# A change to a kernel

A Trainium2 kernel in raw Bass. Each change is traced through the code before it is run; then its result is given, and at the end why.

## The inputs

The reference program's inputs, by name, type and shape:

~~~text
L0_attn_x: float32 [8, 256, 128]
L0_attn_W_in: float32 [256, 128]
L0_attn_W_conv: float32 [128, 1, 4]
L0_attn_b_conv: float32 [128]
L0_attn_W_xproj: float32 [32, 128]
L0_attn_W_dt: float32 [128, 128]
L0_attn_b_dt: float32 [128]
L0_attn_A_log: float32 [128, 16]
L0_attn_ln_gamma: float32 [128]
L0_attn_ln_beta: float32 [128]
L0_attn_W_out: float32 [128, 128]
L0_attn_b_out: float32 [128]
L0_ffn_gate_w: float32 [8, 128]
L0_ffn_gate_up_w: float32 [8, 1024, 128]
L0_ffn_down_w: float32 [8, 128, 512]
~~~

## The kernel

This version passes the check below. Parts that the changes do not touch are left out, as marked.

~~~python
from contextlib import ExitStack
import concourse.bass as bass
from concourse import mybir
ALU = mybir.AluOpType
ACT = mybir.ActivationFunctionType
AX = mybir.AxisListType
F32 = mybir.dt.float32
F32R = mybir.dt.float32r
BF16 = mybir.dt.bfloat16
I32 = mybir.dt.int32
I16 = mybir.dt.int16
U32 = mybir.dt.uint32
P = 128
B, L, D = 8, 256, 128
T = B * L
C = T // P
GROUPS, GC = 4, C // 4
GT = GC * P
E, F, TOPK = 8, 512, 2
FC = F // P
J = TOPK * C
NT = (T * TOPK - E) // P + E
RING = 3
HEAD = 5
LOOPS = (NT - 1 - HEAD) // RING
GU = 2 * F
WCOLS = GU + FC * D
N = 16
TAPS = 4
PAD = TAPS
BLEN = L + PAD
EPS = 1e-5
BC_PARTS = 3
BCR = BC_PARTS * 2 * N
IN_BANK, Z_BANK, DT_BANK, BC_BANK, DECAY_BANK = 2, 4, 6, 7, 4
Y_BANK = (0, 1, 6, 7)
TURN_BANK = (0, 0, 0)
LOGITS_BANK = (2, 2, 2, 4)
ARRIVALS = 4
DVE_SPLITS = 2
LAG = 4
K_IOTA, K_TRI, K_CENTRE, K_IDENT = 0, P, 2 * P, 3 * P
K_TILE = 4 * P
K_BLOCK = K_TILE + C
K_P = K_BLOCK + J
K_SEL = K_P + 1
K_COLS = K_SEL + 2 * N
V_BCONV, V_BDT, V_GAMMA, V_BETA, V_CONV = 0, 1, 2, 3, 4
V_ALOG = V_CONV + TAPS
V_COLS = V_ALOG + N
M_INX, M_INZ, M_DT, M_OUT, M_BOUT, M_BC = 0, D, 2 * D, 3 * D, 4 * D, 5 * D
M_GATE = M_BC + BCR
M_COLS = M_GATE + E
assert GU == 2 * FC * D
assert HEAD + LOOPS * RING == NT - 1
def past(value):
    return not isinstance(value, int) or value > 0
def tile_steps(engine, step):
    for i in range(1, HEAD):
        step(i, i % RING)
# ... lines 61 to 64 left out
def macaron_block(nc, x_in, experts_in, consts_in, vectors_in, mats_in, out):
    with ExitStack() as ctx:
        def sb(name, shape, dt=F32):
            return ctx.enter_context(nc.sbuf_tensor(name, shape, dt))
        def sem(name):
            return ctx.enter_context(nc.semaphore(name))
        xn_dram = [nc.dram_tensor(f"xn_rows_{l}", (T, D), F32).ap() for l in range(2)]
        y_dram = [nc.dram_tensor(f"expert_rows_{l}", (TOPK * T, D), F32).ap() for l in range(2)]
        ps = ctx.enter_context(nc.psum_tensor("ps", [P, 8, 512], F32))
# ... lines 74 to 76 left out
        ident = consts[:, K_IDENT:K_IDENT + P]
# ... lines 78 to 90 left out
        out_w = sb("out_w", [P, P])
# ... lines 92 to 95 left out
        xn = sb("xn", [P, C, D])
        xnT = sb("xnT", [P, B, BLEN])
        stats = sb("stats", [P, C, 6])
        mv = sb("mv", [P, C, 2])
        var_e = sb("var_e", [P, C])
        rstd = sb("rstd", [P, C])
        yrstd = sb("yrstd", [P, C])
# ... lines 103 to 105 left out
        shared = sb("shared", [P, max(8 * GT, C * E * E + (T // GROUPS) * TOPK + 3 * J * NT // 2)])
# ... lines 107 to 124 left out
        JP = J // GROUPS
# ... lines 126 to 157 left out
        hc = shared[:, 0:4 * GT].rearrange("p (r t) -> p r t", r=4)
        silu = shared[:, 4 * GT:6 * GT].rearrange("p (r t) -> p r t", r=2)
        soft = shared[:, 0:4 * GT]
        c_row = shared[:, 4 * GT:8 * GT].rearrange("p (r t) -> p r t", r=4)
        bc = sb("bc", [P, T], BF16)
        bc_rest = hidden[0:2 * 2 * N, 2, :]
        rings = ring_space[:, 0:6 * GT].rearrange("p (r t) -> p r t", r=6)
        bx, hs = [rings[:, 0], rings[:, 1], gelu, hact], rings[:, 2:6]
        consts_in_s, vectors_in_s, mats_in_s = sem("consts_loaded"), sem("vectors_loaded"), sem("mats_loaded")
        x_loaded = [sem(f"x_loaded_{g}") for g in range(GROUPS)]
        w_loaded = [sem(f"w_loaded_{i}") for i in range(ARRIVALS)]
        w_hi_done, w_lo_by_dve, w_lo_by_pool = sem("w_hi_done"), sem("w_lo_by_dve"), sem("w_lo_by_pool")
        dve_order, act_order, pool_order = sem("dve_order"), sem("act_order"), sem("pool_order")
        consts_ready = sem("consts_ready")
        setup_mm, setup_copied = sem("setup_mm"), sem("setup_copied")
        xnT_padded = sem("xnT_padded")
        var_ready, rstd_ready, shift_ready = sem("var_ready"), sem("rstd_ready"), sem("shift_ready")
        xn_ready = sem("xn_ready")
        xn_turned, xnT_ready = sem("xn_turned"), sem("xnT_ready")
        xn_stored = [sem(f"xn_stored_{g}") for g in range(GROUPS)]
        logits_ready, ldiff_ready, e2_ready = sem("logits_ready"), sem("ldiff_ready"), sem("e2_ready")
        picked_ready, prefix_ready = sem("picked_ready"), sem("prefix_ready")
        onehot_ready, onehot_used = sem("onehot_ready"), sem("onehot_used")
        ids_ready, index_ready = sem("ids_ready"), sem("index_ready")
# ... lines 182 to 195 left out
            sem("dg_ready"), sem("bc_hi_done"), sem("bc_rest_done"), sem("bc_mid_done"), sem("bc_ready"))
        cb_added, decay_padded, delta_ready = sem("cb_added"), sem("decay_padded"), sem("delta_ready")
        pool_delta_ready, pool_dg_ready = sem("pool_delta_ready"), sem("pool_dg_ready")
        b_spread, c_spread, c_copied, decay_ready = sem("b_spread"), sem("c_spread"), sem("c_copied"), sem("decay_ready")
        bx_ready, h_ready, hc_ready, hc_summed = sem("bx_ready"), sem("h_ready"), sem("hc_ready"), sem("hc_summed")
        yT_ready, y_turned, out_done, out_added = sem("yT_ready"), sem("y_turned"), sem("out_done"), sem("out_added")
        yvar_ready, yrstd_ready = sem("yvar_ready"), sem("yrstd_ready")
        stored = sem("stored")
        def spread(ap, axis, shape):
            return ap.unsqueeze(axis).to_broadcast(shape)
        def batch_pair(q):
            return xnT[:, 2 * q:2 * q + 2, PAD:BLEN]
        def grp(g):
            return slice(g * GC, (g + 1) * GC)
        def w_rest(engine, e, done):
            engine.wait_ge(w_hi_done, e + 1)
            come = arrival[e % ARRIVALS]
            engine.tensor_tensor(w_lo[:, e, :], come[:, 0:GU], w_hi[:, e, :].bitcast(F32), ALU.subtract)
            engine.tensor_tensor(w_down[:, e, :, 1, :], come[:, GU:WCOLS].rearrange("p (f d) -> p f d", f=FC),
                                 w_down[:, e, :, 0, :].bitcast(F32), ALU.subtract).then_inc(done, 1)
        block = ctx.enter_context(nc.Block())
        @block.sync
        def _(sp):
            for g in range(GROUPS):
                sp.dma_start(x[:, grp(g), :], x_in[:, grp(g), :]).then_inc(x_loaded[g], 16)
                if g == 0:
                    sp.dma_start(consts[:], consts_in).then_inc(consts_in_s, 16)
            sp.dma_start(mats[:], mats_in).then_inc(mats_in_s, 16)
            sp.dma_start(vectors[:], vectors_in).then_inc(vectors_in_s, 16)
            for e in range(ARRIVALS):
                sp.dma_start(arrival[e], experts_in[:, e, :]).then_inc(w_loaded[e], 16)
            for l in range(2):
                rows = xn_dram[l].rearrange("(c p) d -> p c d", p=P)
                y_rows = y_dram[l].rearrange("(k c p) d -> p k c d", k=TOPK, p=P)
                for g in range(GROUPS):
                    sp.wait_ge(xn_ready, 2 * l * GROUPS + g + 1)
                    sp.dma_start(rows[:, grp(g), :], xn[:, grp(g), :]).then_inc(xn_stored[g], 16)
                if l == 0:
                    for e in range(ARRIVALS, E):
                        before = e - ARRIVALS
                        sp.wait_ge(w_hi_done, before + 1)
                        if before < DVE_SPLITS:
                            sp.wait_ge(w_lo_by_dve, before + 1)
                        else:
                            sp.wait_ge(w_lo_by_pool, before + 1 - DVE_SPLITS)
                        sp.dma_start(arrival[e % ARRIVALS], experts_in[:, e, :]).then_inc(w_loaded[e % ARRIVALS], 16)
                for r in range(RING):
                    sp.wait_ge(scattered[r], 16 * (l + 1) * (NT // RING))
                for g in range(GROUPS):
                    for k in range(TOPK):
                        sp.dma_start(ybuf[g][:, k], y_rows[:, k, grp(g), :]).then_inc(y_loaded[g], 16)
            for g in range(GROUPS):
                sp.wait_ge(x_moved, GROUPS + g + 1)
                sp.dma_start(out[:, grp(g), :], x[:, grp(g), :]).then_inc(stored, 16)
            sp.wait_ge(stored, 16 * GROUPS)
        @block.gpsimd
        def _(pool):
            order = [0]
            def chain(ins):
                order[0] += 1
                ins.then_inc(pool_order, 1)
                pool.wait_ge(pool_order, order[0])
            pool.memset(ones_b[:], 1.0)
            pool.memset(ones_f[:], 1.0)
            pool.memset(picked[:, C, :], 0.0)
            pool.memset(xnT[:, :, 0:PAD], 0.0).then_inc(xnT_padded, 1)
            chain(pool.memset(neg_half[:], -0.5))
            def rsqrt(s, g):
                v = grp(g)
                pool.wait_ge(var_ready, s * GROUPS + g + 1)
                pool.tensor_tensor(rstd[:, v], var_e[:, v], neg_half[:, v], ALU.pow).then_inc(rstd_ready, 1)
            def rsqrt_y(g):
                v = grp(g)
                pool.wait_ge(yvar_ready, g + 1)
                pool.tensor_tensor(yrstd[:, v], var_y[:, v], neg_half[:, v], ALU.pow).then_inc(yrstd_ready, 1)
            def ffn(l):
                t0 = l * NT
                def get(t):
                    r = t % RING
                    if t >= RING:
                        pool.wait_ge(x_turned, t0 + t - RING + 1)
                    pool.indirect_dma_start(
                        out=xg[:, r, :], out_offset=None, in_=xn_dram[l],
                        in_offset=bass.IndirectOffsetOnAxis(ap=get_i[:, t:t + 1].bitcast(U32), axis=0),
                        bounds_check=T - 1, oob_is_err=False).then_inc(gathered[r], 16)
                def put(t):
                    pool.wait_ge(y_ready, t0 + t + 1)
                    pool.indirect_dma_start(
                        out=y_dram[l], in_=ysb[:, t % RING, :], in_offset=None,
                        out_offset=bass.IndirectOffsetOnAxis(ap=put_i[:, t:t + 1].bitcast(U32), axis=0),
                        bounds_check=TOPK * T - 1, oob_is_err=False).then_inc(scattered[t % RING], 16)
                pool.wait_ge(index_ready, l + 1)
                for g in range(GROUPS):
                    pool.wait_ge(xn_stored[g], 16 * (l + 1))
                for t in range(RING):
                    get(t)
                for t in range(RING, NT + RING):
                    if t < NT:
                        get(t)
                    if t >= 2 * RING:
                        put(t - 2 * RING)
                for t in range(NT - RING, NT):
                    put(t)
            def scale_experts(l, g):
                pool.wait_ge(y_loaded[g], 16 * TOPK * (l + 1))
                pool.tensor_tensor(ybuf[g][:, 1], ybuf[g][:, 1],
                                   spread(half_w[:, 1, grp(g)], 2, [P, GC, D]), ALU.mult).then_inc(y_scaled[1], 1)
            def mamba():
                scale_experts(0, 0)
                scale_experts(0, 1)
                rsqrt(1, 0)
                scale_experts(0, 2)
                rsqrt(1, 1)
                scale_experts(0, 3)
                rsqrt(1, 2)
                rsqrt(1, 3)
                pool.wait_ge(setup_copied, 3)
                pool.wait_ge(xn_ready, 2 * GROUPS)
                pool.tensor_tensor(x[:], x[:], spread(out_c[:], 1, [P, C, D]), ALU.add).then_inc(cb_added, 1)
                pool.wait_ge(cb_added, 1)
                for q in range(2, GROUPS):
                    cols = slice(q * GT, (q + 1) * GT)
                    pool.wait_ge(log_done, q + 1)
                    pool.wait_ge(pos_done, q + 1)
                    pool.tensor_tensor(delta[:, cols], delta[:, cols], soft[:, cols], ALU.add
                                       ).then_inc(pool_delta_ready, 1)
                    pool.wait_ge(pool_delta_ready, q - 1)
                    pool.tensor_tensor(gate[:, cols], gate[:, cols], delta[:, cols], ALU.mult).then_inc(pool_dg_ready, 1)
                    pool.wait_ge(pool_dg_ready, q - 1)
                def step(k, n, ring_new):
                    pool.wait_ge(h_ready, k + 1)
                    pool.wait_ge(c_copied, k + 1)
                    if not ring_new:
                        pool.wait_ge(hc_summed, k - 3)
                    pool.tensor_tensor(hc[:, n % 4, :], hs[:, n % 4, :], c_row[:, n % 4, :],
                                       ALU.mult).then_inc(hc_ready, 1)
                for n in range(N):
                    step(n, n, n < 4)
                with pool.Fori(1, GROUPS) as q:
                    for n in range(N):
                        step(q * N + n, n, False)
            for g in range(GROUPS):
                rsqrt(0, g)
            for e in range(DVE_SPLITS, E):
                w_rest(pool, e, w_lo_by_pool)
            ffn(0)
            mamba()
            rsqrt_y(0)
            for g in range(GROUPS):
                if g + 1 < GROUPS:
                    rsqrt_y(g + 1)
                rsqrt(2, g)
            ffn(1)
            for g in range(GROUPS):
                scale_experts(1, g)
        @block.scalar
        def _(act):
            def copy_turned(s, g):
                act.wait_ge(xn_turned, s * GROUPS + g + 1)
                nc.scalar.copy(batch_pair(g), ps[:, TURN_BANK[s] + g % 2, :].rearrange("p (b t) -> p b t", b=2)
                               ).then_inc(xnT_ready, 1)
            order = [0]
            def normalise(s, g):
                act.wait_ge(shift_ready, s // 2 * GROUPS + g + 1)
                if s:
                    act.wait_ge(xn_stored[g], 16)
                for c in range(g * GC, (g + 1) * GC):
                    i = nc.scalar.activation(xn[:, c, :], x[:, c, :], ACT.Identity, bias=shift[:, c:c + 1],
                                             scale=rstd[:, c:c + 1])
                i.then_inc(xn_ready, 1)
            def scale_experts(l, g):
                act.wait_ge(y_loaded[g], 16 * TOPK * (l + 1))
                for c in range(GC):
                    i = nc.scalar.activation(ybuf[g][:, 0, c, :], ybuf[g][:, 0, c, :], ACT.Copy,
                                             scale=half_w[:, 0, g * GC + c:g * GC + c + 1])
                i.then_inc(y_scaled[0], 1)
            def load_table(function, i):
                nc.scalar.activation(table_use[:, i:i + 1], consts[:, 0:1], function)
            def split_weights(e):
                act.wait_ge(w_loaded[e % ARRIVALS], 16 * (e // ARRIVALS + 1))
                come = arrival[e % ARRIVALS]
                nc.scalar.copy(w_hi[:, e, :], come[:, 0:GU])
                nc.scalar.copy(w_down[:, e, :, 0, :], come[:, GU:WCOLS].rearrange("p (f d) -> p f d", f=FC)
                               ).then_inc(w_hi_done, 1)
            def ffn(l):
                t0 = l * NT
                act.wait_ge(ldiff_ready, l + 1)
                nc.scalar.activation(e2[:], ldiff[:], ACT.Exp).then_inc(e2_ready, 1)
                load_table(ACT.Gelu, 2 + l)
                def x_hi(t, r):
                    act.wait_ge(x_turned, t0 + t + 1)
                    if past(t0 + t - RING + 1):
                        act.wait_ge(up_done, t0 + t - RING + 1)
                    nc.scalar.copy(xT_hi[:, r, :], ps[:, 0, 0:P]).then_inc(xT_hi_done, 1)
                def act_gelu(t):
                    act.wait_ge(gate_done, t0 + t + 1)
                    if past(t0 + t):
                        act.wait_ge(hact_done, 2 * (t0 + t))
                    nc.scalar.activation(gelu, ps[:, 1, :], ACT.Gelu).then_inc(gelu_done, 1)
                def h_hi(t, r):
                    act.wait_ge(h_turned, t0 + t + 1)
                    if past(t0 + t - RING + 1):
                        act.wait_ge(down_done, t0 + t - RING + 1)
                    nc.scalar.copy(hT_hi[:, r, :], ps[:, 3, :]).then_inc(hT_hi_done, 1)
                def y_first(t):
                    act.wait_ge(down_done, t0 + t + 1)
                    if past(t0 + t):
                        act.wait_ge(y_ready, t0 + t)
                    nc.scalar.copy(ya[:], ps[:, 4, 0:D]).then_inc(ya_done, 1)
                def step(i, r):
                    if not (isinstance(i, int) and i == NT - 1):
                        x_hi(i + 1, (r + 1) % RING)
                    h_hi(i - 1, (r - 1) % RING)
                    act_gelu(i)
                    if not (isinstance(i, int) and i == 1):
                        y_first(i - 2)
                x_hi(0, 0)
                act_gelu(0)
                x_hi(1, 1)
                tile_steps(act, step)
                h_hi(NT - 1, (NT - 1) % RING)
                y_first(NT - 2)
                y_first(NT - 1)
            def mamba():
# ... lines 420 to 433 left out
                def exp_minus(cols, groups):
                    act.wait_ge(abs_done, groups)
                    nc.scalar.activation(soft[:, cols], soft[:, cols], ACT.Exp, scale=-1.0).then_inc(exp_done, 1)
                load_table(ACT.Silu, 0)
                for g in range(3):
# ... lines 439 to 457 left out
                def decay(q, n):
                    from_delta = delta[:, bass.ds(q * GT, GT)].rearrange("p (b t) -> p b t", b=2)[:, :, 1:L]
                    to = ps[:, DECAY_BANK + n % 2, :].rearrange("p (b t) -> p b t", b=2)[:, :, 1:L]
                    nc.scalar.activation(to, from_delta, ACT.Exp, scale=neg_a[:, n:n + 1]).then_inc(decay_ready, 1)
                def copy_c(k, n, first, ring_new):
                    act.wait_ge(c_spread, k + 1)
                    if not ring_new:
                        act.wait_ge(hc_ready, k - 3)
                    if not first:
                        act.wait_ge(h_ready, k)
                    nc.scalar.copy(c_row[:, n % 4, :], ps[:, 2 + n % 2, :]).then_inc(c_copied, 1)
                act.wait_ge(decay_padded, 1)
                act.wait_ge(delta_ready, 1)
# ... lines 471 to 479 left out
                        copy_c(q * N + n, n, False, False)
                        decay(q + (n + 1) // N, (n + 1) % N)
                for n in range(N):
                    copy_c((GROUPS - 1) * N + n, n, False, False)
                    if n + 1 < N:
                        decay(GROUPS - 1, n + 1)
            for g in range(GROUPS + 1):
                if g < GROUPS:
                    normalise(0, g)
                if g:
                    copy_turned(0, g - 1)
            for e in range(E):
                split_weights(e)
            act.wait_ge(setup_mm, 1)
            nc.scalar.copy(conv_w[:].rearrange("p a b -> p (a b)"), ps[:, 5, :]).then_inc(setup_copied, 1)
            act.wait_ge(setup_mm, 2)
            nc.scalar.copy(out_w[:], ps[:, 6, 0:P]).then_inc(setup_copied, 1)
            nc.scalar.activation(neg_a[:], vectors[:, V_ALOG:V_ALOG + N], ACT.Exp).then_inc(act_order, 1)
            order[0] += 1
            act.wait_ge(act_order, order[0])
            nc.scalar.mul(neg_a[:], neg_a[:], -1.0).then_inc(act_order, 1)
            order[0] += 1
            act.wait_ge(act_order, order[0])
            ffn(0)
            mamba()
            for g in range(GROUPS + 1):
                if g < GROUPS:
                    normalise(2, g)
                if g:
                    copy_turned(2, g - 1)
            ffn(1)
            for g in range(GROUPS):
                scale_experts(1, g)
        @block.tensor
        def _(pe):
            def turn_group(s, g):
                pe.wait_ge(xn_ready, s * GROUPS + g + 1)
                if g >= 2:
                    pe.wait_ge(xnT_ready, s * GROUPS + g - 1)
                for c in range(GC):
                    t = pe.transpose(ps[:, TURN_BANK[s] + g % 2, c * P:(c + 1) * P], xn[:, g * GC + c, :], ident)
                t.then_inc(xn_turned, 1)
            gu_hi, gu_lo = (w[:].rearrange("p e w -> p (e w)") for w in (w_hi, w_lo))
            dn_hi_lo = w_down[:].rearrange("p e f s d -> p (e f s d)")
            def split_product(acc, x_hi, x_lo, w_cols):
                pe.matmul(acc, x_hi, gu_hi[:, w_cols], start=True, stop=False)
                pe.matmul(acc, x_hi, gu_lo[:, w_cols], start=False, stop=False)
                return pe.matmul(acc, x_lo, gu_hi[:, w_cols], start=False, stop=True)
# ... lines 528 to 535 left out
            def route(l):
                pe.wait_ge(picked_ready, l + 1)
                flat = picked[:].rearrange("p c e -> p (c e)")
                w = (C + 1) * E
                pe.matmul(ps[:, 3, 0:w], tri_b[:], flat, start=True, stop=False)
                for s in range(1, C + 1):
                    m = pe.matmul(ps[:, 3, s * E:w], ones_b[:], flat[:, 0:w - s * E], start=False, stop=(s == C))
                m.then_inc(prefix_ready, 1)
                for g in range(GROUPS):
                    pe.wait_ge(onehot_ready, l * GROUPS + g + 1)
                    for i in range(JP):
                        j = g * JP + i
                        m = pe.matmul(ps[:, 4, 0:2 * NT], in_row[:, g % 2, :, i],
                                      ids_rhs[:, :, g, :, i], start=(j == 0), stop=(j == J - 1))
                    m.then_inc(onehot_used, 1)
            def ffn(l):
                t0 = l * NT
                def turn_x(t, r, n):
                    pe.wait_ge(gathered[r], (l * (NT // RING) + n + 1) * 16)
                    if past(t0 + t):
                        pe.wait_ge(xT_ready, t0 + t)
                    pe.transpose(ps[:, 0, 0:P], xg[:, r, :], ident).then_inc(x_turned, 1)
                def gate_p(t, r):
                    pe.wait_ge(xT_ready, t0 + t + 1)
# ... lines 560 to 587 left out
                def read_expert(t, r):
                    pe.reg_load(weights_reg[r], weights_i[0:1, bass.ds(t, 1)])
                def weights_at(r):
                    return pe.snap(weights_reg[r], min_val=0, max_val=(E - 1) * GU)
# ... lines 592 to 612 left out
                def turns_before(i, r):
                    return loop_m[0] + (HEAD + (r - HEAD) % RING + 1) // RING
# ... lines 615 to 625 left out
            def mamba():
                def through_w_in(q):
                    if q >= 2:
                        pe.wait_ge(gate_ready, q - 1)
                    pe.wait_ge(xnT_ready, GROUPS + q + 1)
                    for k in range(TAPS):
                        start = PAD - TAPS + 1 + k
                        pe.matmul(ps[:, IN_BANK + q % 2, :], conv_w[:, k, :], xnT[:, 2 * q:2 * q + 2, start:start + L],
                                  start=(k == 0), stop=(k == TAPS - 1))
                    pe.matmul(ps[:, Z_BANK + q % 2, :], mats[:, M_INZ:M_INZ + D], batch_pair(q),
                              start=True, stop=True).then_inc(xz_done, 1)
                def through_w_dt(q):
                    cols = slice(q * GT, (q + 1) * GT)
                    pe.wait_ge(gate_ready, q + 1)
                    if q:
                        pe.wait_ge(abs_done, q)
                        pe.wait_ge(pos_done, q)
                    pe.matmul(ps[0:BCR, BC_BANK, :], mats[:, M_BC:M_BC + BCR], gate[:, cols], start=True, stop=True)
                    pe.matmul(ps[:, DT_BANK, :], mats[:, M_DT:M_DT + D], gate[:, cols],
                              start=True, stop=True).then_inc(proj_done, 1)
                for j in range(GROUPS + 2):
                    if j < GROUPS:
                        turn_group(1, j)
                    if 1 <= j < GROUPS + 1:
                        through_w_in(j - 1)
                    if j >= 2:
                        through_w_dt(j - 2)
                def spread_bc(q, n, first):
                    k = q * N + n
                    if not first:
                        pe.wait_ge(bx_ready, k - 1)
                    pe.matmul(ps[:, n % 2, :], sel_b[0:BCR, n:n + 1].to_broadcast([BCR, P]),
                              bc[0:BCR, bass.ds(q * GT, GT)], start=True, stop=True).then_inc(b_spread, 1)
                    if not first:
                        pe.wait_ge(c_copied, k - 1)
                    pe.matmul(ps[:, 2 + n % 2, :], sel_b[0:BCR, N + n:N + n + 1].to_broadcast([BCR, P]),
                              bc[0:BCR, bass.ds(q * GT, GT)], start=True, stop=True).then_inc(c_spread, 1)
                def sum_states(q, n, first):
                    k = q * N + n
                    pe.wait_ge(hc_ready, k + 1)
                    if n == 0 and not first:
                        pe.wait_ge(yT_ready, q)
                    pe.matmul(ps[:, 6, :], ident, hc[:, n % 4, :], start=(n == 0), stop=(n == N - 1)
                              ).then_inc(hc_summed, 1)
# ... lines 670 to 672 left out
                for n in range(N):
                    sum_states(0, n, True)
                    spread_bc((n + LAG) // N, (n + LAG) % N, False)
                with pe.Fori(1, GROUPS - 1) as q:
                    for n in range(N):
                        sum_states(q, n, False)
                        spread_bc(q + (n + LAG) // N, (n + LAG) % N, False)
                for n in range(N):
                    sum_states(GROUPS - 1, n, False)
                    if n + LAG < N:
                        spread_bc(GROUPS - 1, n + LAG, False)
                for q in range(GROUPS):
                    pe.wait_ge(yT_ready, GROUPS if q >= 2 else q + 1)
                    y_chunks = [xnT[:, 2 * q + c // 2, PAD + (c % 2) * P:PAD + (c % 2 + 1) * P] for c in range(GC)]
                    for c in range(GC):
                        m = pe.transpose(ps[:, Y_BANK[q], c * P:(c + 1) * P], y_chunks[c], ident)
                    m.then_inc(y_turned, 1)
                    for c in range(GC):
                        m = pe.matmul(ps[:, 2 + q, c * P:(c + 1) * P], y_chunks[c], out_w[:], start=True, stop=True)
                    m.then_inc(out_done, 1)
                for g in range(GROUPS + 1):
                    if g < GROUPS:
                        turn_group(2, g)
                    if g:
                        logits(1, g - 1)
            weights_reg = [pe.alloc_register(f"weights_{r}") for r in range(RING)]
# ... lines 699 to 708 left out
            m.then_inc(setup_mm, 1)
            pe.matmul(ps[:, 6, 0:P], consts[:, K_CENTRE:K_CENTRE + P], out_g[:], start=True, stop=True).then_inc(setup_mm, 1)
            pe.matmul(ps[:, 7, 0:P], beta_b[:], mats[:, M_OUT:M_OUT + D], start=True, stop=True).then_inc(setup_mm, 1)
            route(0)
            ffn(0)
# ... lines 714 to 717 left out
        def _(dve):
            order = [0]
            def chain(ins):
                order[0] += 1
                ins.then_inc(dve_order, 1)
                dve.wait_ge(dve_order, order[0])
            def statistics(rows, g, ready_sem, var=var_e):
                for c in range(GC):
                    i = dve.bn_stats(stats[:, g * GC + c, :], rows(c))
                chain(i)
                for c in range(GC):
                    i = dve.bn_aggr(mv[:, g * GC + c, :], stats[:, g * GC + c, :])
                chain(i)
                dve.tensor_scalar(var[:, grp(g)], mv[:, grp(g), 1], EPS, None, ALU.add).then_inc(ready_sem, 1)
            def input_statistics(g):
                statistics(lambda c: x[:, g * GC + c, :], g, var_ready)
            def mean_shift(s, g):
                dve.wait_ge(rstd_ready, s * GROUPS + g + 1)
                dve.scalar_tensor_tensor(out=shift[:, grp(g)], in0=mv[:, grp(g), 0], scalar=-1.0, in1=rstd[:, grp(g)],
                                         op0=ALU.mult, op1=ALU.mult).then_inc(shift_ready, 1)
            def route(l):
                for part in (slice(0, C - GC), slice(C - GC, C)):
                    n = part.stop - part.start
                    dve.wait_ge(logits_ready, l * GROUPS + part.stop // GC)
                    if part.start == 0:
                        dve.memset(shared[:, 0:C * E * E].rearrange("p (c o) -> p c o", c=C)[:, :, 0:E * E:E + 1], 0.0)
# ... lines 744 to 758 left out
                chain(dve.tensor_reduce(lsel[:], prod[:], AX.X, ALU.add))
                dve.tensor_tensor(ldiff[:], lsel[:, 1], lsel[:, 0], ALU.subtract).then_inc(ldiff_ready, 1)
                dve.wait_ge(prefix_ready, l + 1)
                counts = ps[:, 3, C * E:(C + 1) * E]
# ... lines 763 to 775 left out
                def blocks(ap, n):
                    return spread(ap.rearrange("p (g j) -> p g j", j=JP), 2, [P, GROUPS, n, JP])
# ... lines 778 to 803 left out
            def ffn(l):
                t0 = l * NT
                def x_lo(t, r):
                    dve.wait_ge(xT_hi_done, t0 + t + 1)
                    if past(t0 + t - RING + 1):
                        dve.wait_ge(up_done, t0 + t - RING + 1)
                    dve.tensor_tensor(xT_lo[:, r, :], ps[:, 0, 0:P], xT_hi[:, r, :].bitcast(F32),
                                      ALU.subtract).then_inc(xT_ready, 1)
                def h_act(t):
                    dve.wait_ge(up_done, t0 + t + 1)
                    dve.wait_ge(gelu_done, t0 + t + 1)
                    if past(t0 + t):
                        dve.wait_ge(h_turned, t0 + t)
                    for half in (slice(0, F // 2), slice(F // 2, F)):
                        dve.tensor_tensor(hact[:, half], ps[:, 2, half], gelu[:, half], ALU.mult).then_inc(hact_done, 1)
                def h_lo(t, r):
                    dve.wait_ge(hT_hi_done, t0 + t + 1)
                    if past(t0 + t - RING + 1):
                        dve.wait_ge(down_done, t0 + t - RING + 1)
                    dve.tensor_tensor(hT_lo[:, r, :], ps[:, 3, :], hT_hi[:, r, :].bitcast(F32),
                                      ALU.subtract).then_inc(hT_ready, 1)
                def y_sum(t, r, n):
                    dve.wait_ge(ya_done, t0 + t + 1)
                    if past(l * (NT // RING) + n):
                        dve.wait_ge(scattered[r], (l * (NT // RING) + n) * 16)
                    dve.tensor_tensor(ysb[:, r, :], ps[:, 4, D:2 * D], ya[:], ALU.add).then_inc(y_ready, 1)
                def step(i, r, m=None):
                    if not (isinstance(i, int) and i == NT - 1):
                        x_lo(i + 1, (r + 1) % RING)
                    h_lo(i - 1, (r - 1) % RING)
                    h_act(i)
                    if not (isinstance(i, int) and i == 1):
                        n = (i - 2) // RING if m is None else m + (HEAD + (r - HEAD) % RING - 2) // RING
                        y_sum(i - 2, (r - 2) % RING, n)
                x_lo(0, 0)
                h_act(0)
                x_lo(1, 1)
                for i in range(1, HEAD):
                    step(i, i % RING)
                with dve.Fori(0, LOOPS) as m:
                    for u in range(RING):
                        step(m * RING + (HEAD + u), (HEAD + u) % RING, m)
                step(NT - 1, (NT - 1) % RING)
                h_lo(NT - 1, (NT - 1) % RING)
                y_sum(NT - 2, (NT - 2) % RING, (NT - 2) // RING)
                y_sum(NT - 1, (NT - 1) % RING, (NT - 1) // RING)
            def add_experts(l, g):
                for k in range(TOPK):
                    dve.wait_ge(y_scaled[k], l * GROUPS + g + 1)
                    i = dve.tensor_tensor(x[:, grp(g), :], x[:, grp(g), :], ybuf[g][:, k], ALU.add)
                    if k == 0:
                        chain(i)
                i.then_inc(x_moved, 1)
                dve.wait_ge(x_moved, l * GROUPS + g + 1)
            def mamba():
                def normalise(g):
                    dve.wait_ge(rstd_ready, GROUPS + g + 1)
                    dve.wait_ge(xn_stored[g], 16)
                    for c in range(g * GC, (g + 1) * GC):
                        i = dve.tensor_scalar(xn[:, c, :], x[:, c, :], mv[:, c, 0:1], rstd[:, c:c + 1],
                                              ALU.subtract, ALU.mult)
                    i.then_inc(xn_ready, 1)
                def gate_product(q):
                    dve.wait_ge(silu_done, q + 1)
                    dve.tensor_tensor(gate[:, q * GT:(q + 1) * GT], ps[:, Z_BANK + q % 2, :], silu[:, q % 2, :],
                                      ALU.mult).then_inc(gate_ready, 1)
                def split_bc(q):
                    cols = slice(q * GT, (q + 1) * GT)
# ... lines 872 to 874 left out
                    dve.tensor_tensor(bc_rest, ps[0:2 * 2 * N, BC_BANK, :], bc[0:2 * 2 * N, cols],
                                      ALU.subtract).then_inc(bc_rest_done, 1)
                    dve.wait_ge(abs_done, q + 1)
                    dve.tensor_scalar(delta[:, cols], ps[:, DT_BANK, :], vectors[:, V_BDT:V_BDT + 1], 0.0,
                                      ALU.add, ALU.max).then_inc(pos_done, 1)
                    dve.wait_ge(bc_mid_done, q + 1)
                    dve.tensor_tensor(bc[0:2 * N, cols], bc_rest[0:2 * N, :], bc[0:2 * N, cols],
                                      ALU.subtract).then_inc(bc_ready, 1)
                for g in range(3):
                    add_experts(0, g)
                    if g == 1:
                        normalise(0)
                    input_statistics(g)
                for j in range(GROUPS + 2):
                    if j + 1 < GROUPS:
                        normalise(j + 1)
                    if j + 3 < GROUPS:
                        add_experts(0, j + 3)
                        input_statistics(j + 3)
                    if 1 <= j < GROUPS + 1:
                        gate_product(j - 1)
                    if j == GROUPS:
# ... lines 897 to 902 left out
                for q in range(2):
                    cols = slice(q * GT, (q + 1) * GT)
                    dve.wait_ge(log_done, q + 1)
                    dve.tensor_tensor(delta[:, cols], delta[:, cols], soft[:, cols], ALU.add).then_inc(delta_ready, 1)
                    dve.wait_ge(delta_ready, q + 1)
                    dve.tensor_tensor(gate[:, cols], gate[:, cols], delta[:, cols], ALU.mult).then_inc(dg_ready, 1)
                def y_add(q):
                    dve.wait_ge(hc_summed, (q + 1) * N)
                    at = xnT[:, bass.ds(q * 2, 2), PAD:BLEN]
                    dve.tensor_tensor(at, ps[:, 6, :].rearrange("p (b t) -> p b t", b=2), at,
                                      ALU.add).then_inc(yT_ready, 1)
                def b_times_input(q, n, ring_new=False):
                    dve.wait_ge(b_spread, q * N + n + 1)
                    if not ring_new:
                        dve.wait_ge(h_ready, q * N + n - 3)
                    dve.tensor_tensor(bx[n % 4], ps[:, n % 2, :], gate[:, bass.ds(q * GT, GT)],
                                      ALU.mult).then_inc(bx_ready, 1)
                def scan(q, n, first):
                    k = q * N + n
                    dve.wait_ge(bx_ready, k + 1)
                    dve.wait_ge(decay_ready, k + 1)
                    if not first:
                        dve.wait_ge(hc_ready, k - 3)
                    dve.tensor_tensor_scan(hs[:, n % 4, :], ps[:, DECAY_BANK + n % 2, :], bx[n % 4], 0.0,
                                           ALU.mult, ALU.add).then_inc(h_ready, 1)
                dve.wait_ge(dg_ready, 1)
                b_times_input(0, 0, True)
# ... lines 930 to 941 left out
                for n in range(N):
                    if n + 1 < N:
                        b_times_input(GROUPS - 1, n + 1)
                    scan(GROUPS - 1, n, False)
                    if n == 1:
                        y_add(GROUPS - 2)
                y_add(GROUPS - 1)
                def y_statistics(q):
                    dve.wait_ge(y_turned, q + 1)
                    statistics(lambda c: ps[:, Y_BANK[q], c * P:(c + 1) * P], q, yvar_ready, var_y)
                def add_output(q):
                    dve.wait_ge(yrstd_ready, q + 1)
                    dve.wait_ge(out_done, q + 1)
                    for c in range(GC):
                        at = q * GC + c
                        i = dve.scalar_tensor_tensor(out=x[:, at, :], in0=ps[:, 2 + q, c * P:(c + 1) * P],
                                                     scalar=yrstd[:, at:at + 1], in1=x[:, at, :],
                                                     op0=ALU.mult, op1=ALU.add)
                    i.then_inc(out_added, 1)
                    dve.wait_ge(out_added, q + 1)
                dve.wait_ge(cb_added, 1)
                y_statistics(0)
                for q in range(GROUPS):
                    if q + 1 < GROUPS:
                        y_statistics(q + 1)
                    add_output(q)
                    input_statistics(q)
                    if q >= 1:
                        mean_shift(2, q - 1)
                mean_shift(2, GROUPS - 1)
            dve.wait_ge(consts_in_s, 16)
            dve.tensor_copy(tri_b[:], consts[:, K_TRI:K_TRI + P])
            dve.tensor_copy(sel_b[:], consts[:, K_SEL:K_SEL + 2 * N])
            for g in range(GROUPS):
                dve.wait_ge(x_loaded[g], 16)
                input_statistics(g)
                if g:
                    mean_shift(0, g - 1)
            mean_shift(0, GROUPS - 1)
            dve.tensor_copy(iota_x[:], spread(consts[:, K_IOTA:K_IOTA + P], 2, [P, P, JP]))
            dve.tensor_scalar(tile_x[:], spread(consts[:, K_IOTA:K_IOTA + NT], 2, [P, NT, JP]), float(P), None, ALU.mult)
            dve.tensor_copy(block_b[:], consts[:, K_BLOCK:K_BLOCK + J])
            dve.wait_ge(mats_in_s, 16)
            dve.wait_ge(vectors_in_s, 16)
            dve.wait_ge(xnT_padded, 1)
# ... lines 987 to 994 left out
            dve.wait_ge(setup_mm, 3)
            dve.tensor_tensor(out_c[:], ps[:, 7, 0:P], mats[:, M_BOUT:M_BOUT + D], ALU.add).then_inc(setup_copied, 1)
            ffn(0)
            mamba()
# ... lines 999 to 1002 left out
_INS = ["x_rows", "experts", "consts", "vectors", "mats"]
# ... lines 1004 to 1016 left out
def kernel(**inputs):
# ... lines 1018 to 1036 left out
    args = [nc.dram_tensor(f"in_{k}", arrays[k].shape, mybir.dt.from_np(arrays[k].dtype), kind="ExternalInput").ap()
            for k in _INS]
    args.append(nc.dram_tensor("out_rows", (P, C, D), F32, kind="ExternalOutput").ap())
# ... lines 1040 to 1043 left out
~~~

## The check

Each version is built for the chip and then run in the instruction-level simulator with its race detector on. The run must end, and the outputs must be finite and agree with the reference within bounds. A version can fail by a data race, a semaphore race, a deadlock, NaN or inf, wrong values, a read of memory that it has not written, or a refusal by the build. The simulator fills memory that was never written with NaN and refuses most reads of bytes that still belong to an earlier tile.

## Change 1, to the kernel above

~~~diff
--- before.py
+++ after.py
@@ -33,7 +33,7 @@
 BC_PARTS = 3
 BCR = BC_PARTS * 2 * N
 IN_BANK, Z_BANK, DT_BANK, BC_BANK, DECAY_BANK = 2, 4, 6, 7, 4
-Y_BANK = (0, 1, 6, 7)
+Y_BANK = (0, 1, 7, 6)
 TURN_BANK = (0, 0, 0)
 LOGITS_BANK = (2, 2, 2, 4)
 ARRIVALS = 4
@@ -162,6 +162,7 @@
         bc = sb("bc", [P, T], BF16)
         bc_rest = hidden[0:2 * 2 * N, 2, :]
         rings = ring_space[:, 0:6 * GT].rearrange("p (r t) -> p r t", r=6)
+        out_scaled = shared[:, 0:4 * GT].rearrange("p (q t) -> p q t", q=GROUPS)
         bx, hs = [rings[:, 0], rings[:, 1], gelu, hact], rings[:, 2:6]
         consts_in_s, vectors_in_s, mats_in_s = sem("consts_loaded"), sem("vectors_loaded"), sem("mats_loaded")
         x_loaded = [sem(f"x_loaded_{g}") for g in range(GROUPS)]
@@ -172,7 +173,7 @@
         setup_mm, setup_copied = sem("setup_mm"), sem("setup_copied")
         xnT_padded = sem("xnT_padded")
         var_ready, rstd_ready, shift_ready = sem("var_ready"), sem("rstd_ready"), sem("shift_ready")
-        xn_ready = sem("xn_ready")
+        xn_ready, xn_last_ready = sem("xn_ready"), sem("xn_last_ready")
         xn_turned, xnT_ready = sem("xn_turned"), sem("xnT_ready")
         xn_stored = [sem(f"xn_stored_{g}") for g in range(GROUPS)]
         logits_ready, ldiff_ready, e2_ready = sem("logits_ready"), sem("ldiff_ready"), sem("e2_ready")
@@ -199,6 +200,7 @@
         b_spread, c_spread, c_copied, decay_ready = sem("b_spread"), sem("c_spread"), sem("c_copied"), sem("decay_ready")
         bx_ready, h_ready, hc_ready, hc_summed = sem("bx_ready"), sem("h_ready"), sem("hc_ready"), sem("hc_summed")
         yT_ready, y_turned, out_done, out_added = sem("yT_ready"), sem("y_turned"), sem("out_done"), sem("out_added")
+        out_scaled_s = sem("out_scaled")
         yvar_ready, yrstd_ready = sem("yvar_ready"), sem("yrstd_ready")
         stored = sem("stored")
         def spread(ap, axis, shape):
@@ -207,6 +209,11 @@
             return xnT[:, 2 * q:2 * q + 2, PAD:BLEN]
         def grp(g):
             return slice(g * GC, (g + 1) * GC)
+        def wait_normalised(engine, s, g):
+            if (s, g) == (2, GROUPS - 1):
+                engine.wait_ge(xn_last_ready, 1)
+            else:
+                engine.wait_ge(xn_ready, s * GROUPS + g + 1)
         def w_rest(engine, e, done):
             engine.wait_ge(w_hi_done, e + 1)
             come = arrival[e % ARRIVALS]
@@ -228,7 +235,7 @@
                 rows = xn_dram[l].rearrange("(c p) d -> p c d", p=P)
                 y_rows = y_dram[l].rearrange("(k c p) d -> p k c d", k=TOPK, p=P)
                 for g in range(GROUPS):
-                    sp.wait_ge(xn_ready, 2 * l * GROUPS + g + 1)
+                    wait_normalised(sp, 2 * l, g)
                     sp.dma_start(rows[:, grp(g), :], xn[:, grp(g), :]).then_inc(xn_stored[g], 16)
                 if l == 0:
                     for e in range(ARRIVALS, E):
@@ -340,10 +347,9 @@
                 w_rest(pool, e, w_lo_by_pool)
             ffn(0)
             mamba()
-            rsqrt_y(0)
-            for g in range(GROUPS):
-                if g + 1 < GROUPS:
-                    rsqrt_y(g + 1)
+            for g in range(GROUPS):
+                rsqrt_y(g)
+            for g in range(GROUPS):
                 rsqrt(2, g)
             ffn(1)
             for g in range(GROUPS):
@@ -355,14 +361,20 @@
                 nc.scalar.copy(batch_pair(g), ps[:, TURN_BANK[s] + g % 2, :].rearrange("p (b t) -> p b t", b=2)
                                ).then_inc(xnT_ready, 1)
             order = [0]
-            def normalise(s, g):
-                act.wait_ge(shift_ready, s // 2 * GROUPS + g + 1)
-                if s:
-                    act.wait_ge(xn_stored[g], 16)
+            def normalise(g):
+                act.wait_ge(shift_ready, g + 1)
+                act.wait_ge(xn_stored[g], 16)
                 for c in range(g * GC, (g + 1) * GC):
                     i = nc.scalar.activation(xn[:, c, :], x[:, c, :], ACT.Identity, bias=shift[:, c:c + 1],
                                              scale=rstd[:, c:c + 1])
                 i.then_inc(xn_ready, 1)
+            def scale_output(q):
+                act.wait_ge(yrstd_ready, q + 1)
+                act.wait_ge(out_done, q + 1)
+                for c in range(GC):
+                    i = nc.scalar.activation(out_scaled[:, q, c * P:(c + 1) * P], ps[:, 2 + q, c * P:(c + 1) * P],
+                                             ACT.Copy, scale=yrstd[:, q * GC + c:q * GC + c + 1])
+                i.then_inc(out_scaled_s, 1)
             def scale_experts(l, g):
                 act.wait_ge(y_loaded[g], 16 * TOPK * (l + 1))
                 for c in range(GC):
@@ -483,11 +495,8 @@
                     copy_c((GROUPS - 1) * N + n, n, False, False)
                     if n + 1 < N:
                         decay(GROUPS - 1, n + 1)
-            for g in range(GROUPS + 1):
-                if g < GROUPS:
-                    normalise(0, g)
-                if g:
-                    copy_turned(0, g - 1)
+            for g in range(GROUPS):
+                copy_turned(0, g)
             for e in range(E):
                 split_weights(e)
             act.wait_ge(setup_mm, 1)
@@ -502,18 +511,19 @@
             act.wait_ge(act_order, order[0])
             ffn(0)
             mamba()
-            for g in range(GROUPS + 1):
-                if g < GROUPS:
-                    normalise(2, g)
-                if g:
-                    copy_turned(2, g - 1)
+            for g in range(GROUPS):
+                scale_output(g)
+            for g in range(GROUPS):
+                if g < GROUPS - 1:
+                    normalise(g)
+                copy_turned(2, g)
             ffn(1)
             for g in range(GROUPS):
                 scale_experts(1, g)
         @block.tensor
         def _(pe):
             def turn_group(s, g):
-                pe.wait_ge(xn_ready, s * GROUPS + g + 1)
+                wait_normalised(pe, s, g)
                 if g >= 2:
                     pe.wait_ge(xnT_ready, s * GROUPS + g - 1)
                 for c in range(GC):
@@ -644,10 +654,10 @@
                     pe.matmul(ps[:, DT_BANK, :], mats[:, M_DT:M_DT + D], gate[:, cols],
                               start=True, stop=True).then_inc(proj_done, 1)
                 for j in range(GROUPS + 2):
+                    if 1 <= j < GROUPS + 1:
+                        through_w_in(j - 1)
                     if j < GROUPS:
                         turn_group(1, j)
-                    if 1 <= j < GROUPS + 1:
-                        through_w_in(j - 1)
                     if j >= 2:
                         through_w_dt(j - 2)
                 def spread_bc(q, n, first):
@@ -677,19 +687,32 @@
                     for n in range(N):
                         sum_states(q, n, False)
                         spread_bc(q + (n + LAG) // N, (n + LAG) % N, False)
+                def y_rows(q):
+                    pe.wait_ge(yT_ready, q + 1)
+                    for c in range(GC):
+                        m = pe.transpose(ps[:, Y_BANK[q], c * P:(c + 1) * P], y_chunk(q, c), ident)
+                    m.then_inc(y_turned, 1)
+                def through_w_out(q):
+                    for c in range(GC):
+                        m = pe.matmul(ps[:, 2 + q, c * P:(c + 1) * P], y_chunk(q, c), out_w[:], start=True, stop=True)
+                    m.then_inc(out_done, 1)
+                def y_chunk(q, c):
+                    return xnT[:, 2 * q + c // 2, PAD + (c % 2) * P:PAD + (c % 2 + 1) * P]
                 for n in range(N):
+                    if n == N - 1:
+                        pe.wait_ge(bx_ready, GROUPS * N)
+                        for q in range(GROUPS - 1):
+                            y_rows(q)
+                        pe.wait_ge(c_copied, GROUPS * N)
+                        through_w_out(0)
+                        through_w_out(1)
                     sum_states(GROUPS - 1, n, False)
                     if n + LAG < N:
                         spread_bc(GROUPS - 1, n + LAG, False)
-                for q in range(GROUPS):
-                    pe.wait_ge(yT_ready, GROUPS if q >= 2 else q + 1)
-                    y_chunks = [xnT[:, 2 * q + c // 2, PAD + (c % 2) * P:PAD + (c % 2 + 1) * P] for c in range(GC)]
-                    for c in range(GC):
-                        m = pe.transpose(ps[:, Y_BANK[q], c * P:(c + 1) * P], y_chunks[c], ident)
-                    m.then_inc(y_turned, 1)
-                    for c in range(GC):
-                        m = pe.matmul(ps[:, 2 + q, c * P:(c + 1) * P], y_chunks[c], out_w[:], start=True, stop=True)
-                    m.then_inc(out_done, 1)
+                pe.wait_ge(h_ready, GROUPS * N)
+                through_w_out(2)
+                y_rows(GROUPS - 1)
+                through_w_out(3)
                 for g in range(GROUPS + 1):
                     if g < GROUPS:
                         turn_group(2, g)
@@ -731,8 +754,16 @@
                 dve.tensor_scalar(var[:, grp(g)], mv[:, grp(g), 1], EPS, None, ALU.add).then_inc(ready_sem, 1)
             def input_statistics(g):
                 statistics(lambda c: x[:, g * GC + c, :], g, var_ready)
-            def mean_shift(s, g):
+            def normalise(s, g):
                 dve.wait_ge(rstd_ready, s * GROUPS + g + 1)
+                if s:
+                    dve.wait_ge(xn_stored[g], 16)
+                for c in range(g * GC, (g + 1) * GC):
+                    i = dve.tensor_scalar(xn[:, c, :], x[:, c, :], mv[:, c, 0:1], rstd[:, c:c + 1],
+                                          ALU.subtract, ALU.mult)
+                i.then_inc(xn_last_ready if s == 2 else xn_ready, 1)
+            def mean_shift(g):
+                dve.wait_ge(rstd_ready, 2 * GROUPS + g + 1)
                 dve.scalar_tensor_tensor(out=shift[:, grp(g)], in0=mv[:, grp(g), 0], scalar=-1.0, in1=rstd[:, grp(g)],
                                          op0=ALU.mult, op1=ALU.mult).then_inc(shift_ready, 1)
             def route(l):
@@ -856,13 +887,6 @@
                 i.then_inc(x_moved, 1)
                 dve.wait_ge(x_moved, l * GROUPS + g + 1)
             def mamba():
-                def normalise(g):
-                    dve.wait_ge(rstd_ready, GROUPS + g + 1)
-                    dve.wait_ge(xn_stored[g], 16)
-                    for c in range(g * GC, (g + 1) * GC):
-                        i = dve.tensor_scalar(xn[:, c, :], x[:, c, :], mv[:, c, 0:1], rstd[:, c:c + 1],
-                                              ALU.subtract, ALU.mult)
-                    i.then_inc(xn_ready, 1)
                 def gate_product(q):
                     dve.wait_ge(silu_done, q + 1)
                     dve.tensor_tensor(gate[:, q * GT:(q + 1) * GT], ps[:, Z_BANK + q % 2, :], silu[:, q % 2, :],
@@ -883,11 +907,11 @@
                 for g in range(3):
                     add_experts(0, g)
                     if g == 1:
-                        normalise(0)
+                        normalise(1, 0)
                     input_statistics(g)
                 for j in range(GROUPS + 2):
                     if j + 1 < GROUPS:
-                        normalise(j + 1)
+                        normalise(1, j + 1)
                     if j + 3 < GROUPS:
                         add_experts(0, j + 3)
                         input_statistics(j + 3)
@@ -945,30 +969,27 @@
                     scan(GROUPS - 1, n, False)
                     if n == 1:
                         y_add(GROUPS - 2)
-                y_add(GROUPS - 1)
                 def y_statistics(q):
                     dve.wait_ge(y_turned, q + 1)
                     statistics(lambda c: ps[:, Y_BANK[q], c * P:(c + 1) * P], q, yvar_ready, var_y)
                 def add_output(q):
-                    dve.wait_ge(yrstd_ready, q + 1)
-                    dve.wait_ge(out_done, q + 1)
-                    for c in range(GC):
-                        at = q * GC + c
-                        i = dve.scalar_tensor_tensor(out=x[:, at, :], in0=ps[:, 2 + q, c * P:(c + 1) * P],
-                                                     scalar=yrstd[:, at:at + 1], in1=x[:, at, :],
-                                                     op0=ALU.mult, op1=ALU.add)
-                    i.then_inc(out_added, 1)
+                    dve.wait_ge(out_scaled_s, q + 1)
+                    dve.tensor_tensor(x[:, grp(q), :].rearrange("p c d -> p (c d)"),
+                                      x[:, grp(q), :].rearrange("p c d -> p (c d)"), out_scaled[:, q],
+                                      ALU.add).then_inc(out_added, 1)
                     dve.wait_ge(out_added, q + 1)
+                y_statistics(0)
+                y_statistics(1)
+                y_add(GROUPS - 1)
+                y_statistics(2)
+                y_statistics(3)
                 dve.wait_ge(cb_added, 1)
-                y_statistics(0)
                 for q in range(GROUPS):
-                    if q + 1 < GROUPS:
-                        y_statistics(q + 1)
                     add_output(q)
                     input_statistics(q)
                     if q >= 1:
-                        mean_shift(2, q - 1)
-                mean_shift(2, GROUPS - 1)
+                        mean_shift(q - 1)
+                normalise(2, GROUPS - 1)
             dve.wait_ge(consts_in_s, 16)
             dve.tensor_copy(tri_b[:], consts[:, K_TRI:K_TRI + P])
             dve.tensor_copy(sel_b[:], consts[:, K_SEL:K_SEL + 2 * N])
@@ -976,8 +997,8 @@
                 dve.wait_ge(x_loaded[g], 16)
                 input_statistics(g)
                 if g:
-                    mean_shift(0, g - 1)
-            mean_shift(0, GROUPS - 1)
+                    normalise(0, g - 1)
+            normalise(0, GROUPS - 1)
             dve.tensor_copy(iota_x[:], spread(consts[:, K_IOTA:K_IOTA + P], 2, [P, P, JP]))
             dve.tensor_scalar(tile_x[:], spread(consts[:, K_IOTA:K_IOTA + NT], 2, [P, NT, JP]), float(P), None, ALU.mult)
             dve.tensor_copy(block_b[:], consts[:, K_BLOCK:K_BLOCK + J])
~~~

### Trace

1. Hunks in order.
 - `Y_BANK` becomes (0, 1, 7, 6).
 - `out_scaled` is a new view on `shared[:, 0:4*GT]`.
 - New semaphores are `xn_last_ready` and `out_scaled_s`; `wait_normalised` is a new helper, used by SP and PE.
 - Pool runs all four `rsqrt_y` before the `rsqrt(2, g)`.
 - ACT loses `normalise(0, g)`, gains `scale_output`, and normalises groups 0 to 2 in stage 2.
 - PE in mamba issues `through_w_in(j - 1)` before `turn_group(1, j)`, and moves `y_rows(0)` to `(2)` and `through_w_out(0)`, `(1)` ahead of the last `sum_states`.
 - DVE gets `normalise(s, g)`, a one-argument `mean_shift`, a new order of y statistics, and `add_output` reading `out_scaled`.

2. Counts on `xn_ready`. DVE gives 1..4 (s=0) and 5..8 (s=1); ACT gives 9, 10, 11. `wait_normalised` asks 1..4, 5..8, 9..11, and for (2, 3) `xn_last_ready >= 1`, whose sole increment is DVE's `normalise(2, GROUPS - 1)`. Can ACT's 9 mix with a DVE increment? ACT first waits `shift_ready >= 1`, set by DVE long after its eighth. `shift_ready` now rises 1..3 from `mean_shift(0..2)`, and ACT asks 1..3. Pool's `xn_ready, 2 * GROUPS` still gets its 8. The counts agree.

3. Stage 0 on DVE. `normalise(0, g-1)` waits `rstd_ready >= g`; Pool gives it after `var_ready`. `mv` is ordered by `chain`, which waits for the last `bn_aggr`. Writes to `xn` then go to PE and SP through `xn_ready`. Pool overwrites `rstd` in `rsqrt(1, g)` after `var_ready` 5 and up, which DVE issues after those reads and after chained waits. The ACT loop now only waits `xn_turned` 1..4, and PE's `g >= 2` wait on `xnT_ready` is met by earlier copies. No cycle arises.

4. PE order in mamba: could `through_w_in` wait for something behind it? At j=1, w_in(0) needs `xnT_ready` 5, that is turn(1,0) from j=0. At j=2, w_in(1) needs 6, from turn(1,1). At j=3, w_in(2) needs 7, from turn(1,2), and `gate_ready` 1, already awaited by w_dt(0) at j=2. At j=4, w_in(3) needs 8 and `gate_ready` 2, already awaited by w_dt(1). Part of the ACT body of this stage is left out. No printed wait places a needed turn behind its consumer.

5. Early y work on PE, before `sum_states(3, 15)`. The last `spread_bc` is issued at n=11 (11+4=15), so `bx_ready` 64 is reachable: `b_times_input(3, 15)` needs `b_spread` 64 and `h_ready` 60. `yT_ready` 3 comes from `y_add(2)` at DVE's n=1. `c_copied` 64 needs `c_spread` 64, `hc_ready` 60, `h_ready` 63; scan 62 needs `hc_ready` 59. Pool's step 62 needs `hc_summed` 59, while PE has issued sums through k=62. Nothing there needs the sum for k=63, so PE proceeds.

6. Banks for this work. Banks 0 and 1 held B spreads, all read once `bx_ready` is 64. Banks 2 and 3 held C spreads, all copied once `c_copied` is 64. Bank 7 is `BC_BANK`; its readers, DVE and ACT, come before the scan phase on their queues, so the waits on `bx_ready` and PE's earlier `c_copied` waits lie after them (some of those lines are left out). Does the interleaving disturb bank 6, whose accumulation is open? The Trainium skill's PSUM page says a `first_mm` clears written bits only in its own bank, and these go to 0, 1, 7, 2, 3. Bank 6 keeps its sum.

7. After the last sum, `h_ready` 64 means every scan has read banks 4 and 5, so `through_w_out(2)` and `(3)` may write them. `y_rows(3)` writes bank 6 only after `yT_ready` 4, which `y_add(3)` gives after reading bank 6. Had 6 stayed third in `Y_BANK`, the early transpose would have hit the open sum; the swap answers that.

8. DVE order: stats 0 and 1 wait `y_turned` 1, 2, given before sum 63; PE's waits for those need only `bx_ready` 64 and `yT_ready` 3. Then `y_add(3)` waits `hc_summed` 64, and stats 2, 3 follow. PE's later `h_ready` 64 precedes y statistics on DVE. All four groups of `mv` are used for y and later rewritten by `input_statistics(q)` on the same engine, after `var_y` was formed. Pool's four `rsqrt_y` need `yvar_ready` 1..4, none of which needs `rsqrt(2, ...)`. This ordering cannot stall.

9. `out_scaled` overlays `hc`. Slot q of 512 columns is `hc` slot q, last used by n=12, 13, 14, 15. Does ACT's write overtake PE's read? `scale_output(0)` and `(1)` wait `out_done` 1 and 2, whose matmuls follow sums n=12 and 13 (and 14) on PE; `(2)` and `(3)` wait 3 and 4, after sum 15. The Trainium skill's TensorE page says matmuls start and complete in program order, so each slot has been read. Pool's writes precede those reads by `hc_ready`. `soft` shares the columns but ends before `hc` begins.

10. Operands: the ACT Copy reads PSUM fp32 with a [P,1] `scale` and writes SBUF, the form `scale_experts` uses for its scale. `add_output` adds two SBUF tensors of 512 columns after `out_scaled_s` q+1; x is guarded by `cb_added`, still awaited before the first add. DVE's `route(1)` reuses `shared` after those reads, which DVE has waited for by `out_added` q+1.

11. Stage 2 tail. `turn_group(2, 0)` writes bank 0 after `xn_ready` 9, which follows `shift_ready` 1, hence after all y statistics. Group 3 waits `xn_last_ready` and `xnT_ready` 10. ACT alternates `normalise(g)`, `copy_turned(2, g)`: copy 0 needs turn 0 only, copy 3 needs DVE's group 3, which needs `rstd_ready` 12 and `xn_stored[3]` 16. Logits write banks 2 and 4; the inside of `logits` is left out, but it consumes the copied `xnT`, and each `copy_turned(2, ...)` follows all `scale_output` reads on ACT's FIFO. PE's y reads of `xnT` precede the turns on which the copies wait. SP stores group 3 behind `xn_last_ready`.

12. Values: (x - mean) * rstd replaces the equivalent scale-and-bias, and scaling by `yrstd` before adding is the same sum. The riskiest new access is `scale_output` writing over `hc`, closed by `act.wait_ge(out_done, q + 1)` with in-order matmuls; the early PSUM use is closed by `bx_ready` and `c_copied` at `GROUPS * N`. No fault is found in the printed lines, so the forecast is a pass, with the residual doubt in the omitted ACT and logits lines.

Verdict before the run: it passes the check (chance of passing: 88 in 100).

### Result

The version passed the check.

## Why change 1 passed

A near version failed with a semaphore race:

~~~text
SemaphoreRace: DVE (I-4964) increments semaphore 124:xn_ready from 10 to 11 and is not ordered after SP (I-95)'s wait for it >= 9, which can be met by Activation (I-1589) (incremented it to 9) and also by this update: on hardware the wait may pass after either.
~~~

From that version to this one:

~~~diff
--- before.py
+++ after.py
@@ -174,5 +174,5 @@
         xnT_padded = sem("xnT_padded")
         var_ready, rstd_ready, shift_ready = sem("var_ready"), sem("rstd_ready"), sem("shift_ready")
-        xn_ready = sem("xn_ready")
+        xn_ready, xn_last_ready = sem("xn_ready"), sem("xn_last_ready")
         xn_turned, xnT_ready = sem("xn_turned"), sem("xnT_ready")
         xn_stored = [sem(f"xn_stored_{g}") for g in range(GROUPS)]
@@ -210,4 +210,9 @@
         def grp(g):
             return slice(g * GC, (g + 1) * GC)
+        def wait_normalised(engine, s, g):
+            if (s, g) == (2, GROUPS - 1):
+                engine.wait_ge(xn_last_ready, 1)
+            else:
+                engine.wait_ge(xn_ready, s * GROUPS + g + 1)
         def w_rest(engine, e, done):
             engine.wait_ge(w_hi_done, e + 1)
@@ -231,5 +236,5 @@
                 y_rows = y_dram[l].rearrange("(k c p) d -> p k c d", k=TOPK, p=P)
                 for g in range(GROUPS):
-                    sp.wait_ge(xn_ready, 2 * l * GROUPS + g + 1)
+                    wait_normalised(sp, 2 * l, g)
                     sp.dma_start(rows[:, grp(g), :], xn[:, grp(g), :]).then_inc(xn_stored[g], 16)
                 if l == 0:
@@ -519,5 +524,5 @@
         def _(pe):
             def turn_group(s, g):
-                pe.wait_ge(xn_ready, s * GROUPS + g + 1)
+                wait_normalised(pe, s, g)
                 if g >= 2:
                     pe.wait_ge(xnT_ready, s * GROUPS + g - 1)
@@ -757,5 +762,5 @@
                     i = dve.tensor_scalar(xn[:, c, :], x[:, c, :], mv[:, c, 0:1], rstd[:, c:c + 1],
                                           ALU.subtract, ALU.mult)
-                i.then_inc(xn_ready, 1)
+                i.then_inc(xn_last_ready if s == 2 else xn_ready, 1)
             def mean_shift(g):
                 dve.wait_ge(rstd_ready, 2 * GROUPS + g + 1)
~~~

The place where the near version broke was the hand-off of the last normalised rows. Stage 2 now uses two engines: ACT runs `normalise(g)` for groups 0 to 2, and DVE runs `normalise(2, GROUPS - 1)`. In the printed code nothing makes DVE wait for ACT's three increments. DVE needs only `rstd_ready` 12 and `xn_stored[3]`.

The near version let both engines raise `xn_ready`. Its message shows DVE taking it from 10 to 11, so it came third, ahead of one ACT group. The message also states the rule: SP's wait for 9 "can be met by Activation" and "also by this update". The value then no longer says whose rows are ready. By the code, PE's wait for 11, meant for group 2, could likewise have passed with group 2 unwritten (not run).

The line that keeps it right is `i.then_inc(xn_last_ready if s == 2 else xn_ready, 1)`, with `wait_normalised` sending both SP and PE to `xn_last_ready` for (2, 3). `xn_ready` then takes 1 to 8 from DVE and 9 to 11 from ACT. ACT's part starts only after `shift_ready` 1, which DVE gives after its eighth. `xn_last_ready` has a single increment.

On a chip. No chip run of this version is shown, and a pass in the simulator leaves that open.

The trace in hindsight. The forecast was right. Step 2 decided it: it asked whether ACT's 9 could mix with a DVE increment and found one sole increment on `xn_last_ready`. It did not say that DVE's last group is unordered with ACT's, and step 12 ranked the `hc` overlay as riskier. Step 8 is false in "need only bx_ready 64 and yT_ready 3": `y_turned` 1 and 2 come from `y_rows(0)` and `y_rows(1)`, which wait for `yT_ready` 1 and 2; 3 belongs to `y_rows(2)`. Its conclusion stands. Steps 4, 6 and 11 leaned partly on left-out ACT and `logits` lines; the pass settles those doubts for the simulator only.

To carry over. When a change splits the increments of one counting semaphore between two engines, check, for every wait for a smaller value, that each later increment is ordered after the wait or after the increments that the wait counts; if it is ordered after neither, give the second engine its own semaphore and move every waiter of that group to it.
